# A change to a kernel

A Trainium2 kernel in Tile. Each change is traced through the code before it is run; then its result is given, and at the end why.

## The inputs

From the reference program:

~~~python
kernel_name = 'mk_conv_attn_hybrid_d2_conv_nhwc128_221a8e'
~~~

The reference program's inputs, by name, type and shape:

~~~text
x: float32 [4, 48, 48, 128]
L0_conv_in_proj_w: float32 [512, 128]
L0_conv_conv_w: float32 [256, 1, 3, 3]
L0_conv_conv_b: float32 [256]
L0_conv_x_proj_w: float32 [4, 40, 256]
L0_conv_dt_proj_w: float32 [4, 256, 8]
L0_conv_dt_proj_b: float32 [4, 256]
L0_conv_A_logs: float32 [1024, 16]
L0_conv_Ds: float32 [1024]
L0_conv_norm_g: float32 [256]
L0_conv_norm_b: float32 [256]
L0_conv_out_proj_w: float32 [128, 256]
L1_ffn_sigma: float32 [16]
L1_ffn_phi: float32 [4096, 16]
L1_ffn_M_u: float32 [4, 3, 128, 128]
L1_ffn_M_phi_plus: float32 [4, 16, 128, 128]
L1_ffn_M_phi_minus: float32 [4, 16, 128, 128]
L1_ffn_log_weights: float32 [4]
L1_ffn_gumbel: float32 [4]
~~~

## The kernel

This version passes the check below. Parts that the changes do not touch are left out, as marked.

~~~python
from contextlib import ExitStack
import concourse.bass as bass
import concourse.tile as tile
from concourse import mybir
from concourse.masks import make_identity
from concourse._compat import with_exitstack
F32 = mybir.dt.float32
AF = mybir.ActivationFunctionType
ALU = mybir.AluOpType
AX = mybir.AxisListType
PSUM = bass.MemoryType.PSUM
DRAM = bass.MemoryType.DRAM
P = 128
B, H, W, C = 4, 48, 48, 128
L = H * W
NJ = L // 256
D, NS, R, K = 256, 16, 8, 4
NH = D // P
CS = 384
SUB = 384
NT = L // P
G4, DL, C4, Q4 = 4, 32, 4, 4
# ... lines 23 to 31 stand in the diff
        self.es = ExitStack()
        for p, (bufs, space) in pools.items():
            setattr(self, p, self.es.enter_context(
                tc.tile_pool(name=f"{name}_{p}", bufs=bufs, side=side, space=space, reuse_waits="tile")))
    def close(self):
        self.es.close()
@with_exitstack
def hybrid_kernel(ctx: ExitStack, tc: tile.TileContext, a: dict, out: bass.AP):
    nc = tc.nc
    ctx.enter_context(tc.manual_schedule())
    wp = ctx.enter_context(tc.tile_pool(name="w", bufs=1, side="left"))
    keep = ctx.enter_context(tc.tile_pool(name="keep", bufs=1, side="left"))
    res = ctx.enter_context(tc.tile_pool(name="res", bufs=1, space=DRAM))
    dram = ctx.enter_context(tc.tile_pool(name="dram", bufs=3, space=DRAM))
    psm = ctx.enter_context(tc.tile_pool(name="psm", bufs=1, side="left", space=PSUM))
    ident = wp.tile([P, P], F32, name="ident")
    make_identity(nc, ident)
    mhalf = wp.tile([P, NT], F32, name="mhalf")
    nc.vector.memset(mhalf, -0.5)
    def load(name, shape, src):
        t = wp.tile(shape, F32, name=name)
        nc.scalar.dma_start(t, src)
# ... lines 54 to 59 left out
    A = load("A", [P, K, NH * G4, Q4], a["A_logs"])
# ... lines 61 to 63 left out
    owg = load("owg", [P, NH, C], a["out_proj_wT"].rearrange("(h p) c -> p h c", p=P))
    owb = wp.tile([P, NH, C], F32, name="owb")
# ... lines 66 to 70 left out
    dsum = wp.tile([P, NH], F32, name="dsum")
# ... lines 72 to 74 left out
    gmean = wp.tile([P, C // 4, 4], F32, name="gmean")
    nc.vector.memset(gmean, 0.25)
    nc.gpsimd.affine_select(gmean, gmean, pattern=[[-4, C // 4], [0, 4]], compare_op=ALU.is_ge,
                            fill=0.0, base=0, channel_multiplier=1)
    nc.gpsimd.affine_select(gmean, gmean, pattern=[[4, C // 4], [0, 4]], compare_op=ALU.is_ge,
                            fill=0.0, base=3, channel_multiplier=-1)
    gmean = gmean.rearrange("p g c -> p (g c)")
    dmean = wp.tile([P, P], F32, name="dmean")
    nc.vector.memset(dmean, 1.0 / D)
    nident = wp.tile([P, P], F32, name="nident")
    nc.vector.tensor_scalar_mul(nident, ident, -1.0)
    onerow = wp.tile([64, 1], F32, name="onerow")
    nc.vector.memset(onerow, 0.0)
    nc.gpsimd.affine_select(onerow, onerow, pattern=[[0, 1]], compare_op=ALU.not_equal, fill=1.0,
                            base=-R, channel_multiplier=1)
    spread = wp.tile([64, Q4, C4, DL], F32, name="spread")
    nc.vector.memset(spread, 0.0)
    nc.gpsimd.affine_select(spread, spread, pattern=[[-C4, Q4], [-1, C4], [0, DL]],
                            compare_op=ALU.not_equal, fill=1.0, base=-32, channel_multiplier=1)
    csum = wp.tile([P, DL], F32, name="csum")
    nc.vector.tensor_reduce(csum, ident.rearrange("p (c j) -> p j c", j=DL), AX.X, ALU.add)
    mone = wp.tile([P, 1], F32, name="mone")
    nc.vector.memset(mone, -1.0)
    shift = wp.tile([P, 1], F32, name="shift")
    nc.vector.memset(shift, -SHIFT)
# ... lines 100 to 130 stand in the diff
        st = pool.tile([P, L // SUB, 6], F32, tag="gst", name=f"gst{b}")
        g = pool.tile([P, 5], F32, tag="gg", name=f"gg{b}")
        mv = pool.tile([P, 2], F32, tag="gmv", name=f"gmv{b}")
        xT = pool.tile([P, L], F32, tag="xT", name=f"xT{b}")
        xpad = pool.tile([P, H + 2, W + 2], F32, tag="xpad", name=f"xpad{b}")
        nc.gpsimd.memset(xpad, 0.0)
        xc = xcs[b] = [keep.tile([P, H, W], F32, tag=f"xc{h}", name=f"xc{b}_{h}") for h in range(NH)]
        rows, parts = SUB // W, SUB // P
        def cols(i):
            return slice(i * SUB, (i + 1) * SUB)
        def enter(i):
            now = {}
            def pe():
                x = pool.tile([P, parts, C], F32, tag=f"tok{i % 2}", name=f"x{b}_{i}")
                nc.sync.dma_start(x, a["x"][b, cols(i)].rearrange("(i p) c -> p i c", p=P))
                now["ps"] = mm_tile(f"tr{b}_{i}")
                for t in range(parts):
                    nc.tensor.transpose(now["ps"][:, t * P:(t + 1) * P], x[:, t], ident)
            def rest():
                nc.vector.tensor_copy(xT[:, cols(i)], now["ps"][:, :SUB])
                nc.vector.bn_stats(st[:, i], xT[:, cols(i)])
                if i == L // SUB - 1:
                    nc.vector.bn_aggr(mv, st)
            tasks.append((pe, rest, False))
        def mean():
            now = {}
            def pe():
                now["ps"] = mm_tile(f"gm{b}")
                nc.tensor.matmul(now["ps"][:, 0:1], gmean, mv[:, 0:1], start=True, stop=True)
            def rest():
                nc.vector.tensor_copy(g[:, 0:1], now["ps"][:, 0:1])
                nc.vector.tensor_tensor(g[:, 1:2], mv[:, 0:1], g[:, 0:1], ALU.subtract)
                nc.vector.scalar_tensor_tensor(g[:, 2:3], g[:, 1:2], g[:, 1:2], mv[:, 1:2], ALU.mult, ALU.add)
            tasks.append((pe, rest, True))
        def var():
            now = {}
            def pe():
                now["ps"] = mm_tile(f"gv{b}")
                nc.tensor.matmul(now["ps"][:, 0:1], gmean, g[:, 2:3], start=True, stop=True)
            def rest():
                nc.vector.tensor_scalar_add(g[:, 3:4], now["ps"][:, 0:1], 1e-5)
                nc.gpsimd.tensor_tensor(g[:, 3:4], g[:, 3:4], mhalf[:, 0:1], ALU.pow)
                for i in range(L // SUB):
                    nc.vector.tensor_scalar(xT[:, cols(i)], xT[:, cols(i)], g[:, 0:1], g[:, 3:4],
                                            ALU.subtract, ALU.mult)
            tasks.append((pe, rest, True))
        def proj(h, i, z):
            now = {}
            def pe():
                now["ps"] = mm_tile(f"ip{b}_{h}_{i}_{z}")
                nc.tensor.matmul(now["ps"][:, :SUB], win[:, z * D + h * P:z * D + (h + 1) * P], xT[:, cols(i)],
                                 start=True, stop=True)
            def rest():
                if z:
                    t = pool.tile([P, SUB], F32, tag=f"z{i % 2}", name=f"z{b}_{h}_{i}")
                    nc.scalar.copy(t, now["ps"][:, :SUB])
                    nc.sync.dma_start(zs[h, :, cols(i)], t)
                    return
                nc.scalar.copy(xpad[:, 1 + i * rows:1 + (i + 1) * rows, 1:W + 1],
                               now["ps"][:, :SUB].rearrange("p (r w) -> p r w", w=W))
# ... lines 191 to 215 left out
    def start_y(b):
        yaccs[b] = [keep.tile([P, H, W], F32, tag=f"ya{h}", name=f"ya{b}_{h}") for h in range(NH)]
        for h in range(NH):
            nc.vector.tensor_scalar_mul(yaccs[b][h], xcs[b][h], dsum[:, h:h + 1])
    def in_order(t, k, lo, n):
        if k % 2 == 0:
            return t[:, lo // W:(lo + n) // W, :]
        return t.rearrange("p h w -> p w h")[:, lo // H:(lo + n) // H, :]
    def mm_tile(name):
        return psm.tile([P, 512], F32, tag="mm", name=name)
    class Chunk:
        def __init__(self, b, k, c):
            self.b, self.k, self.lo = b, k, c * CS
            self.name = f"{b}_{k}_{c}"
            self.bc, self.rep = {}, []
            self.rev = k >= 2
            self.first = c == (NCH - 1 if self.rev else 0)
            self.last = c == (0 if self.rev else NCH - 1)
        def scanned(self, g):
            if self.rev:
                return slice((g + 1) * CS - 1, g * CS - 1 if g else None, -1)
            return slice(g * CS, (g + 1) * CS)
        def prep(self, pool):
            k, name, xc = self.k, self.name, xcs[self.b]
            yield
            xd = self.xd = pool.xd.tile([64, CS], F32, tag="xd", name=f"xd{name}")
            bcd = self.bcd = dram.tile([32, CS], F32, tag="bcd", name=f"bcd{name}")
            ps = mm_tile(f"xp{name}")
            for h in range(NH):
                nc.tensor.matmul(ps[:64, :CS], xw[:, h, k, :], in_order(xc[h], k, self.lo, CS),
                                 start=(h == 0), stop=(h == NH - 1))
            yield 2 * CS
            nc.scalar.activation(xd, ps[:64, :CS], AF.Identity, bias=onerow)
            yield
            u, l = [pool.one.tile([P, NH, CS], F32, tag=f"tmp{v}", name=f"{v}{name}") for v in "ul"]
            re = pool.one.tile([P, NH, 2, CS], F32, tag="re", name=f"re{name}")
            for h in range(NH):
                ps = mm_tile(f"dt{name}_{h}")
                nc.tensor.matmul(ps[:, :CS], dtw[:, k, h * P:(h + 1) * P], xd[:R + 1], start=True, stop=True)
                yield CS
                nc.scalar.activation(re[:, h, 1], ps[:, :CS], AF.Abs)
                nc.scalar.activation(re[:, h, 0], ps[:, :CS], AF.Relu)
                if h == 0:
                    nc.sync.dma_start(bcd, xd[32:64])
                yield
            e = re[:, :, 1]
            yield 0
            nc.scalar.activation(e, e, AF.Exp, scale=-1.0)
            nc.scalar.activation(u, e, AF.Identity, bias=1.0)
            yield
# ... lines 266 to 278 stand in the diff
                ps = mm_tile(f"sp{name}_{h}")
                for i, (w, t) in enumerate(((ident, e[:, h]), (nident, u[:, h]), (ident, l[:, h]), (ident, re[:, h, 0]))):
                    nc.tensor.matmul(ps[:, :CS], w, t, start=(i == 0), stop=(i == 3))
                yield 4 * CS
                nc.scalar.copy(re[:, h, 0], ps[:, :CS])
                x = in_order(xc[h], k, self.lo, CS)
                w = x.shape[2]
                nc.vector.tensor_tensor(re[:, h, 1].rearrange("p (r w) -> p r w", w=w),
                                        ps[:, :CS].rearrange("p (r w) -> p r w", w=w), x, ALU.mult)
                if h == 1:
                    store(0)
                yield
            yield 0
            store(1)
            load(0)
            yield
            yield 0
            load(1)
            yield
        def fetch(self, i, pool):
            t = self.bc[i] = pool.one.tile([P, CS], F32, tag=f"bc{i}", name=f"bc{self.name}_{i}")
            for c in range(C4):
                nc.sync.dma_start(t[c * DL:(c + 1) * DL], self.bcd[4 * i + c].partition_broadcast(DL))
    class Unit:
# ... lines 303 to 306 left out
        def spread(self, ps):
            self.bt = ps.tile([P, 512], F32, tag="B", name=f"B{self.name}")
            nc.tensor.matmul(self.bt[:, :CS], spread[32:64, self.q].rearrange("p c j -> p (c j)"),
                             self.ch.xd[32:64], start=True, stop=True)
        def enter(self, pool):
            s = self.s = pool.tile([P, G4, CS], F32, tag="s", name=f"s{self.name}")
            bt = self.ch.bc[self.q] if self.pool else self.bt[:, :CS]
            eng = nc.gpsimd if self.pool else nc.vector
            eng.tensor_tensor(s, self.ch.rep[self.h][:, 1], bt.unsqueeze(1).to_broadcast([P, G4, CS]), ALU.mult)
        def scan(self, g, ps):
            ch = self.ch
            dA = ps.tile([P, 512], F32, tag="dA", name=f"dA{self.name}_{g}")
            nc.scalar.activation(dA[:, :CS], ch.rep[self.h][:, 0, g], AF.Exp,
                                 scale=A[:, ch.k, self.h * G4 + g, self.q:self.q + 1])
            s = self.s.rearrange("p g t -> p (g t)")[:, ch.scanned(g)]
            nc.vector.tensor_tensor_scan(s, dA[:, CS - 1::-1] if ch.rev else dA[:, :CS], s,
                                         0.0 if ch.first else carry[:, self.h, self.q, g:g + 1], ALU.mult, ALU.add)
        def times_c(self):
            ch = self.ch
            if not ch.last:
                end = 0 if ch.rev else CS - 1
                nc.gpsimd.tensor_copy(carry[:, self.h, self.q].unsqueeze(2), self.s[:, :, end:end + 1])
            nc.gpsimd.tensor_tensor(self.s, self.s, ch.bc[Q4 + self.q].unsqueeze(1).to_broadcast([P, G4, CS]), ALU.mult)
        def sum_c(self, ps):
# ... lines 331 to 333 left out
            for g in range(G4):
                nc.tensor.matmul(ch.y[g * DL:(g + 1) * DL, :CS], csum, self.s[:, g], start=(self.q == 0),
# ... lines 336 to 340 left out
    NCH = L // CS
    POOLED = ((0, 3), (1, 1), (1, 3))
    order = [(k, c) for k in range(K) for c in (range(NCH) if k < 2 else reversed(range(NCH)))]
# ... lines 344 to 360 left out
    def scans(b, chunks, preps, front, back, work, work_cols):
# ... lines 362 to 384 left out
        def refill(s, i):
            if 0 <= s < len(units) and s // len(quads) + 1 < len(chunks):
                u, nxt = units[s], chunks[s // len(quads) + 1]
# ... lines 388 to 426 left out
    def epilogue(b, T, pool, ps):
# ... lines 428 to 430 left out
        sq, zr = {}, {}
        nc.sync.dma_start(T, tokens(a["x"][b]))
        def center(i):
            J, m = blocks[i]
            at, n = slice(256 * J, 256 * (J + m)), 256 * m
            mu = ps.two.tile([P, 512], F32, tag="mu", name=f"mu{b}_{i}")
            for h in range(NH):
                nc.tensor.matmul(mu[:, :n], dmean, yf[h][:, at], start=(h == 0), stop=(h == NH - 1))
            sq[i] = pool.tile([P, NH, 512], F32, tag=f"esq{i % 2}", name=f"sq{b}_{i}")
            for h in range(NH):
                v = yf[h][:, at]
                nc.vector.tensor_tensor(v, v, mu[:, :n], ALU.subtract)
                nc.scalar.activation(sq[i][:, h, :n], v, AF.Square)
        def variance(i):
            J, m = blocks[i]
            for t in range(2 * m):
                for h in range(NH):
                    nc.tensor.matmul(var[:, 2 * J + t:2 * J + t + 1],
                                     sq[i][:, h, 256 * (t // 2) + t % 2:256 * (t // 2 + 1):2],
                                     dmean[:, 0:1], start=(h == 0), stop=(h == NH - 1))
        def gate(i):
            J, m = blocks[i]
            at, n = slice(256 * J, 256 * (J + m)), 256 * m
            zr[i] = pool.tile([P, NH, 512], F32, tag=f"zr{i % 2}", name=f"zr{b}_{i}")
            nc.sync.dma_start(zr[i][:, :, :n], zs[:, :, at].rearrange("h p t -> p h t"))
            nc.scalar.activation(zr[i][:, :, :n], zr[i][:, :, :n], AF.Silu)
            for h in range(NH):
                v = yf[h][:, at]
                nc.vector.tensor_tensor(v, v, zr[i][:, h, :n], ALU.mult)
        def project(i):
            J0, m = blocks[i]
            for J in range(J0, J0 + m):
                o = ps.two.tile([P, 2, 2, C], F32, tag="mu", name=f"op{b}_{J}")
                for f in range(2):
                    for h in range(NH):
                        nc.tensor.matmul(o[:, 0, f], yf[h][:, 256 * J + f:256 * (J + 1):2], owg[:, h],
                                         start=(h == 0), stop=(h == NH - 1))
                    for h in range(NH):
                        nc.tensor.matmul(o[:, 1, f], zr[i][:, h, 256 * (J - J0) + f:256 * (J - J0 + 1):2], owb[:, h],
                                         start=(h == 0), stop=(h == NH - 1))
                for f in range(2):
                    t = T[:, J, f]
                    nc.vector.scalar_tensor_tensor(t, o[:, 0, f], rd[:, 2 * J + f:2 * J + f + 1], t, ALU.mult, ALU.add)
                nc.vector.tensor_tensor(T[:, J], T[:, J], o[:, 1], ALU.add)
        n = len(blocks)
        for i in range(n + 1):
            if i < n:
                center(i)
            if i > 0:
                variance(i - 1)
        rd = pool.tile([P, NT], F32, tag="rd", name=f"rd{b}")
        nc.vector.tensor_scalar_add(rd, var[:, :NT], 1e-5)
        nc.gpsimd.tensor_tensor(rd, rd, mhalf, ALU.pow)
        for i in range(n + 1):
            if i < n:
                gate(i)
            if i > 0:
                project(i - 1)
        exp_ln()
    def attention(b, T, pool, ps):
# ... lines 491 to 497 stand in the diff
                    nc.tensor.transpose(p[:, f * P:(f + 1) * P], xn[:, J, f, :], ident)
                nc.scalar.copy(xnT[:, 256 * J:256 * (J + 1)], p[:, :256])
        sm = pool.one.tile([P, NT, len(chunks)], F32, tag="sm", name=f"sm{b}")
        po = [ps.pso.tile([P, 512], F32, tag=f"o{q}", name=f"o{b}_{q}") for q in range(len(chunks))]
        def values(i, e, q):
            lo, w = chunks[q]
            nc.tensor.matmul(po[q][:, :w], xn[:, i // 2, i % 2, :], e[:, lo:lo + w], start=(i == 0), stop=(i == NT - 1))
        e = None
        for i in range(NT + 1):
            nxt = pool.two.tile([P, L], F32, tag="e", name=f"e{b}_{i}") if i < NT else None
            for q, (lo, w) in enumerate(chunks):
                if i < NT:
                    p = ps.pss.tile([P, 512], F32, tag="s", name=f"s{b}_{i}_{q}")
                    nc.tensor.matmul(p[:, :w], xnT[:, i * P:(i + 1) * P], xnT[:, lo:lo + w], start=True, stop=True)
                    nc.scalar.activation(nxt[:, lo:lo + w], p[:, :w], AF.Exp, bias=shift, accum_out=sm[:, i, q:q + 1])
                if i > 0:
                    values(i - 1, e, q)
                yield
            e = nxt
        oT = pool.one.tile([P, L], F32, tag="oT", name=f"oT{b}")
        for q, (lo, w) in enumerate(chunks):
            if q % 2:
                nc.scalar.copy(oT[:, lo:lo + w], po[q][:, :w])
            else:
                nc.vector.tensor_copy(oT[:, lo:lo + w], po[q][:, :w])
        den = pool.one.tile([P, NT], F32, tag="den", name=f"den{b}")
        nc.vector.tensor_reduce(den, sm, AX.X, ALU.add)
        nc.vector.reciprocal(den, den)
        yield
        for i in range(0, NT, 2):
            p = ps.pss.tile([P, 512], F32, tag="s", name=f"otr{b}_{i}")
            for f in range(2):
                nc.tensor.transpose(p[:, f * P:(f + 1) * P], oT[:, (i + f) * P:(i + f + 1) * P], ident)
            for f in range(2):
# ... lines 532 to 540 stand in the diff
        m = one.tile([P, 2], F32, name="m")
        nc.vector.tensor_add(lg, lg, gu)
        nc.vector.tensor_reduce(m[:, 0:1], lg, AX.X, ALU.max)
        nc.vector.tensor_scalar(lg, lg, m[:, 0:1], None, ALU.subtract)
        nc.scalar.activation(lg, lg, AF.Exp)
        nc.vector.tensor_reduce(m[:, 0:1], lg, AX.X, ALU.add)
        nc.vector.reciprocal(m[:, 0:1], m[:, 0:1])
        nc.vector.tensor_scalar_mul(lg, lg, m[:, 0:1])
        nc.vector.tensor_reduce(m[:, 0:1], lg, AX.X, ALU.max)
        nc.vector.tensor_scalar(hard, lg, m[:, 0:1], None, ALU.is_equal)
        nc.vector.memset(m[:, 1:2], 1.0)
        for i in range(NF):
            nc.vector.tensor_tensor(hard[:, i:i + 1], hard[:, i:i + 1], m[:, 1:2], ALU.mult)
            nc.vector.tensor_tensor(m[:, 1:2], m[:, 1:2], hard[:, i:i + 1], ALU.subtract)
        nc.vector.tensor_sub(wts, hard, lg)
        nc.vector.tensor_add(wts, wts, lg)
        sg, quarter = [one.tile([P, KF], F32, name=n) for n in ("sg", "quarter")]
# ... lines 558 to 575 stand in the diff
                nc.sync.dma_start(t, a[src][:, k].rearrange("i d e -> d i e"))
            W = pool.two.tile([P, 2, NF, P], F32, tag="W", name=f"W{k}")
            for i in range(NF):
                nc.scalar.activation(W[:, 0, i], ident, AF.Copy, scale=ws[:, k, i:i + 1])
# ... lines 580 to 710 stand in the diff
    def run(tasks, lag):
        open_ = []
        for pe, rest, after in tasks:
            while open_ and (after or len(open_) == lag):
                open_.pop(0)()
            pe()
            open_.append(rest)
        for rest in open_:
            rest()
    def last(gen):
        for x in gen:
            pass
        return x
    turn = Stage(tc, "p", "left", one=(1, SB))
    begin0 = Stage(tc, "pp", "right", mm=(4, PSUM))
    run(prologue(0, turn.one, lambda name: begin0.mm.tile([P, 512], F32, tag="t", name=name)), 3)
    activate(0)
    turn.close()
    begin0.close()
# ... lines 730 to 735 stand in the diff
        if b == 0:
            work, cols = mixture(back, back), MIX_COLS
        else:
            work, cols = stu(b - 1, back, back), STU_COLS
        scans(b, *begun, front, back, work, cols)
        back.close()
        front.close()
        turn = Stage(tc, f"t{b}", "left", one=(1, SB))
        back = Stage(tc, f"a{b}", "right", one=(1, SB), two=(2, SB))
        T = back.one.tile([P, NJ, 2, C], F32, tag="T", name=f"T{b}")
        ps = Stage(tc, f"e{b}", "right", one=(1, PSUM), two=(3, PSUM))
        epilogue(b, T, turn.one, ps)
        ps.close()
        ps = Stage(tc, f"ap{b}", "right", pss=(2, PSUM), pso=(1, PSUM))
        tasks = prologue(b + 1, turn.one, mm_tile) if b + 1 < B else []
        parts = [f for pe, rest, _ in tasks for f in (pe, rest)]
        at = attention(b, T, back, ps)
        for i in range((NT + 1) * 5):
            next(at)
            if i % 4 < 3 and parts:
                parts.pop(0)()
        assert not parts
        turn.close()
        if b + 1 < B:
            activate(b + 1)
            front = Stage(tc, f"f{b + 1}", "left", one=(1, SB), xd=(3, SB), rep=(3, SB))
            pieces = begin_scans(b + 1, front)
        else:
            pieces = iter(())
        begun = None
        def piece():
            return next(pieces, begun) or begun
        for _ in at:
            begun = piece()
        for _ in begin_stu(b, T, back, ps):
            begun = piece()
        for x in pieces:
            begun = x or begun
        if b + 1 < B:
# ... lines 775 to 781 stand in the diff
def kernel(**inputs):
    import numpy as np
    import concourse.bacc as bacc
    from concourse.bass_utils import run_bass_kernel_spmd
    i = {n: np.asarray(v) for n, v in inputs.items()}
    l0, l1 = "L0_conv_", "L1_ffn_"
    xw = np.zeros((D, K, 64), np.float32)
# ... lines 789 to 796 stand in the diff
        "conv_w": i[l0 + "conv_w"].reshape(D, 9),
        "conv_b": i[l0 + "conv_b"],
        "x_proj_wT": xw,
        "dt_proj_wT": np.concatenate([i[l0 + "dt_proj_w"].transpose(2, 0, 1), i[l0 + "dt_proj_b"][None]]),
        "A_logs": i[l0 + "A_logs"].reshape(K, NH * G4, DL, Q4, C4).transpose(4, 2, 0, 1, 3).reshape(P, K, NH * G4, Q4),
        "Ds": i[l0 + "Ds"],
        "norm_g": i[l0 + "norm_g"],
        "norm_b": i[l0 + "norm_b"],
        "out_proj_wT": i[l0 + "out_proj_w"].T,
        "sigma": i[l1 + "sigma"],
        "phi": phi,
        "M_u": i[l1 + "M_u"],
        "M_phi_plus": i[l1 + "M_phi_plus"],
        "M_phi_minus": i[l1 + "M_phi_minus"],
        "log_weights": i[l1 + "log_weights"],
        "gumbel": i[l1 + "gumbel"],
# ... lines 813 to 815 left out
    for n, v in lay.items():
        arrays[f"in_{n}"] = v = np.ascontiguousarray(v)
        aps[n] = nc.dram_tensor(f"in_{n}", v.shape, mybir.dt.from_np(v.dtype), kind="ExternalInput").ap()
    out = nc.dram_tensor("out_0", (B, L, C), F32, kind="ExternalOutput").ap()
# ... lines 820 to 822 left out
    return r.results[0]["out_0"].reshape(B, H, W, C)
~~~

## The check

Each version is built for the chip and then run in the instruction-level simulator with its race detector on. The run must end, and the outputs must be finite and agree with the reference within bounds. A version can fail by a data race, a semaphore race, a deadlock, NaN or inf, wrong values, a read of memory that it has not written, or a refusal by the build. The simulator fills memory that was never written with NaN and refuses most reads of bytes that still belong to an earlier tile. Tile gives a tile its slot at its first write; tiles of one tag take their slots in the order in which the code first writes them, while other ready work may be reordered; a deadlock over slots is found when the kernel is built.

## Change 1, to the kernel above

~~~diff
--- before.py
+++ after.py
@@ -23,9 +23,11 @@
 KF = 16
 NF = 4
 LA = L // 2
-CONV = 288
-PLACE = [3, 2, 1, 0]
-BLOCKS = [(0, 288, 0, 144), (288, 576, 2, 0), (576, 864, 3, 0), (864, 1152, 3, 0)]
+LF = LA // 2
+NM = (LF + P - 1) // P
+KP = [min(P, LF - J * P) for J in range(NM)]
+SLOT = 2 * (LF + 1)
+BLOCKS = [(0, 128, 0, 72), (128, 256, 2, 16), (256, 384, 4, 32), (384, 512, 5, 0), (512, 576, 5, 0)]
 SHIFT = 55.0
 class Stage:
     def __init__(self, tc, name, side, **pools):
@@ -100,31 +102,26 @@
     carry = wp.tile([P, NH, Q4, G4], F32, name="carry")
     zs = res.tile([NH, P, L], F32, name="zd")
     td = res.tile([L, C], F32, name="td")
-    ud = res.tile([P, 2, LA + 1], F32, name="ud")
-    gd = res.tile([KF, P, 2, NF, C], F32, name="gd")
-    mud = res.tile([P, NF, 3, C], F32, name="mud")
+    ud = res.tile([P, 2 + L], F32, name="ud")
+    gd = res.tile([KF, P, 2, 2 * NF - 2, C], F32, name="gd")
+    mud = res.tile([P, 2 * NF - 2, 3, C], F32, name="mud")
+    fd = res.tile([KF, 3, 2, LF + P], F32, name="fd")
     def tokens(x):
         return x.rearrange("(J p f) c -> p J f c", p=P, f=2)
     def exp_ln():
         nc.scalar.preload_act_table_set("natural_log_exp_and_others")
-    def normed(t, dst, eps, pool, name):
-        n, m = NT, NT // 3
-        s = pool.tile([P, n], F32, tag="ln_s", name=f"ln_s{name}")
-        v = pool.tile([P, n], F32, tag="ln_v", name=f"ln_v{name}")
-        src, d3 = (x.rearrange("p J f c -> p (J f) c") for x in (t, dst))
-        for i in range(3):
-            at = slice(i * m, (i + 1) * m)
-            x, d, si, vi = src[:, at], d3[:, at], s[:, at], v[:, at]
-            sq = pool.tile([P, m, C], F32, tag="ln_sq", name=f"ln_sq{name}_{i}")
-            nc.vector.tensor_reduce(si, x, AX.X, ALU.add)
-            nc.vector.tensor_scalar_mul(si, si, 1.0 / C)
-            nc.vector.tensor_tensor(d, x, si.unsqueeze(2).to_broadcast([P, m, C]), ALU.subtract)
-            nc.scalar.activation(sq, d, AF.Square)
-            nc.vector.tensor_reduce(vi, sq, AX.X, ALU.add)
-            nc.vector.tensor_scalar(vi, vi, 1.0 / C, eps, ALU.mult, ALU.add)
-            nc.gpsimd.tensor_tensor(vi, vi, mhalf[:, :m], ALU.pow)
-            nc.vector.tensor_tensor(d, d, vi.unsqueeze(2).to_broadcast([P, m, C]), ALU.mult)
-            yield i
+    def normed_block(x, d, eps, pool, name):
+        k, m = x.shape[:2]
+        s, v = [pool.tile([P, NT], F32, tag=f"ln_{n}", name=f"ln_{n}{name}")[:k, :m] for n in "sv"]
+        sq = pool.tile([P, NT // 3, C], F32, tag="ln_sq", name=f"ln_sq{name}")[:k, :m]
+        nc.vector.tensor_reduce(s, x, AX.X, ALU.add)
+        nc.vector.tensor_scalar_mul(s, s, 1.0 / C)
+        nc.vector.tensor_tensor(d, x, s.unsqueeze(2).to_broadcast([k, m, C]), ALU.subtract)
+        nc.scalar.activation(sq, d, AF.Square)
+        nc.vector.tensor_reduce(v, sq, AX.X, ALU.add)
+        nc.vector.tensor_scalar(v, v, 1.0 / C, eps, ALU.mult, ALU.add)
+        nc.gpsimd.tensor_tensor(v, v, mhalf[:k, :m], ALU.pow)
+        nc.vector.tensor_tensor(d, d, v.unsqueeze(2).to_broadcast([k, m, C]), ALU.mult)
     xcs, yaccs, us = {}, {}, {}
     def prologue(b, pool, mm_tile):
         tasks = []
@@ -266,13 +263,14 @@
             yield 0
             nc.scalar.activation(l, u, AF.Ln)
             nc.scalar.activation(u, u, AF.Identity, bias=mone)
-            d = dram.tile([NH, 2, P, CS], F32, tag="dtdu", name=f"dtdud{name}")
+            d = dram.tile([NH, DL, 2, G4, CS], F32, tag="dtdu", name=f"dtdud{name}")
             def store(h):
-                nc.sync.dma_start(d[h].rearrange("s p t -> p s t"), re[:, h])
+                for g in range(G4):
+                    nc.sync.dma_start(d[h, :, :, g], re[g * DL:(g + 1) * DL, h])
             def load(h):
                 rep = pool.rep.tile([P, 2, G4, CS], F32, tag="rep", name=f"rep{name}_{h}")
                 for c in range(C4):
-                    nc.sync.dma_start(rep[c * DL:(c + 1) * DL], d[h].rearrange("s (g p) t -> p s g t", p=DL))
+                    nc.sync.dma_start(rep[c * DL:(c + 1) * DL], d[h])
                 self.rep.append(rep)
             yield
             for h in range(NH):
@@ -491,7 +489,9 @@
         chunks = [(lo, min(512, L - lo)) for lo in range(0, L, 512)]
         xn = pool.one.tile([P, NJ, 2, C], F32, tag="xn", name=f"xn{b}")
         xnT = pool.one.tile([P, L], F32, tag="xnT", name=f"xnT{b}")
-        for i in normed(T, xn, 1e-5, pool.two, f"a{b}"):
+        for i in range(3):
+            x, d = (t.rearrange("p J f c -> p (J f) c")[:, 6 * i:6 * i + 6] for t in (T, xn))
+            normed_block(x, d, 1e-5, pool.two, f"a{b}_{i}")
             for J in range(3 * i, 3 * i + 3):
                 p = ps.pss.tile([P, 512], F32, tag="s", name=f"xtr{b}_{J}")
                 for f in range(2):
@@ -532,9 +532,17 @@
                 t = T[:, i // 2, f, :]
                 nc.vector.scalar_tensor_tensor(t, p[:, f * P:(f + 1) * P], den[:, i + f:i + f + 1], t, ALU.mult, ALU.add)
             yield
-    MIX_COLS = KF * 2 * 2 * (3 + 2 + 1 + 1) * C
-    def mixture(pool, ps):
-        one = pool.one
+    MIX_COLS = KF * 2 * 2 * (6 + 3) * C
+    ws = wp.tile([P, KF, NF], F32, name="ws")
+    def weights(one):
+        ph = one.tile([KF, 2, 2, LF + P + 1], F32, name="ph")
+        nc.sync.dma_start(ph, a["phi"])
+        fc = one.tile([KF, 3, 2, LF + P], F32, name="fc")
+        n = LF + P
+        nc.vector.tensor_copy(fc[:, 0], ph[:, :, 0, :n])
+        nc.vector.tensor_sub(fc[:, 1], ph[:, :, 1, 1:], ph[:, :, 0, :n])
+        nc.vector.tensor_sub(fc[:, 2], ph[:, :, 1, :n], ph[:, :, 0, :n])
+        nc.sync.dma_start(fd, fc)
         lg, gu, hard, wts = [one.tile([P, NF], F32, name=n) for n in ("lg", "gu", "hard", "wts")]
         nc.sync.dma_start(lg, a["log_weights"].partition_broadcast(P))
         nc.sync.dma_start(gu, a["gumbel"].partition_broadcast(P))
@@ -558,18 +566,18 @@
         nc.sync.dma_start(sg, a["sigma"].partition_broadcast(P))
         nc.vector.memset(quarter, 0.25)
         nc.gpsimd.tensor_tensor(sg, sg, quarter, ALU.pow)
-        ws = one.tile([P, KF, NF], F32, name="ws")
         for i in range(NF):
             nc.vector.tensor_scalar_mul(ws[:, :, i], sg, wts[:, i:i + 1])
         mu = one.tile([P, NF, 3, C], F32, name="mu")
         nc.sync.dma_start(mu, a["M_u"].rearrange("i j d e -> d i j e"))
-        mum = one.tile([P, NF, 3, C], F32, name="mum")
-        for i in range(NF):
-            t = mum[:, PLACE[i]]
-            nc.vector.tensor_scalar_mul(t, mu[:, i], wts[:, i:i + 1])
-            if 0 < i < NF - 1:
-                nc.vector.tensor_tensor(t, t, mum[:, PLACE[i - 1]], ALU.add)
+        mum = one.tile([P, 2 * NF - 2, 3, C], F32, name="mum")
+        nc.vector.tensor_scalar_mul(mum[:, 5], mu[:, 0], wts[:, 0:1])
+        for i in range(1, NF):
+            nc.vector.tensor_scalar_mul(mum[:, 6 - 2 * i], mu[:, i], wts[:, i:i + 1])
+            if i < NF - 1:
+                nc.vector.tensor_tensor(mum[:, 5 - 2 * i], mum[:, 7 - 2 * i], mum[:, 6 - 2 * i], ALU.add)
         nc.sync.dma_start(mud, mum)
+    def mixture(pool, ps):
         for k in range(KF):
             M = [pool.two.tile([P, NF, C], F32, tag=f"M{j}", name=f"M{j}_{k}") for j in range(2)]
             for t, src in zip(M, ("M_phi_plus", "M_phi_minus")):
@@ -580,131 +588,172 @@
                 nc.scalar.activation(W[:, 1, i], nident, AF.Copy, scale=ws[:, k, i:i + 1])
             yield 0
             for q in range(2):
-                p = ps.psc.tile([P, NF, C], F32, tag="c", name=f"G{k}_{q}")
-                for i in range(NF):
-                    n = NF - 1 - i
-                    for j in range(2):
-                        if n:
-                            nc.tensor.matmul(p[:, 1:1 + n], W[:, q if j else 0, i],
-                                             M[j][:, i].unsqueeze(1).to_broadcast([P, n, C]),
-                                             start=(i == 0 and j == 0), stop=(i == NF - 2 and j == 1))
-                        else:
-                            nc.tensor.matmul(p[:, 0], W[:, q if j else 0, i], M[j][:, i],
-                                             start=(j == 0), stop=(j == 1))
-                        yield max(n, 1) * C
-                G = pool.two.tile([P, NF, C], F32, tag="Gm", name=f"Gm{k}_{q}")
-                nc.scalar.copy(G, p)
-                nc.sync.dma_start(gd[k, :, q], G)
+                G = pool.two.tile([P, 3, 2, C], F32, tag="Gm", name=f"Gm{k}_{q}")
+                for j in (1, 0):
+                    p = ps.psc.tile([P, 3, C], F32, tag="c", name=f"G{k}_{q}_{j}")
+                    for i in range(NF):
+                        n = NF - 1 - i if j else 1
+                        if i == (NF - 1 if j else 0):
+                            continue
+                        for t in range(2):
+                            nc.tensor.matmul(p[:, :n] if j else p[:, NF - 1 - i], W[:, q if t else 0, i],
+                                             M[t][:, i].unsqueeze(1).to_broadcast([P, n, C]) if j else M[t][:, i],
+                                             start=(t == 0 and (i == 0 or not j)),
+                                             stop=(t == 1 and (i == NF - 2 or not j)))
+                            yield n * C
+                    nc.scalar.copy(G[:, :, j], p)
+                nc.sync.dma_start(gd[k, :, q], G.rearrange("p s j c -> p (s j) c"))
     def begin_stu(b, T, pool, ps):
-        u = us[b] = keep.tile([P, NJ, 2, C], F32, tag="u", name=f"u{b}")
-        uT = pool.one.tile([P, 2, LA + 1], F32, tag="uT", name=f"uT{b}")
+        u = keep.tile([P, NM, 4, C], F32, tag="u", name=f"u{b}")
+        sums = keep.tile([P, NM, 2, C], F32, tag="us", name=f"us{b}")
+        us[b] = u, sums
         nc.sync.dma_start(tokens(td), T)
-        nc.vector.memset(uT[:, :, 0:1], 0.0)
-        for i in normed(T, u, 1e-5, pool.two, f"u{b}"):
+        t = pool.one.tile([P, NM, 4, C], F32, tag="tu", name=f"tu{b}")
+        whole = L // 512
+        nc.sync.dma_start(t[:, :whole], td[:512 * whole].rearrange("(J p j) c -> p J j c", p=P, j=4))
+        nc.sync.dma_start(t[:KP[-1], whole], td[512 * whole:].rearrange("(p j) c -> p j c", j=4))
+        uT = pool.one.tile([P, 2 + L], F32, tag="uT", name=f"uT{b}")
+        nc.vector.memset(uT[:, 0:2], 0.0)
+        yield
+        for J in range(NM):
+            k = KP[J]
+            normed_block(t[:k, J], u[:k, J], 1e-5, pool.two, f"u{b}_{J}")
+            nc.vector.tensor_tensor(sums[:k, J], u[:k, J, 0:2], u[:k, J, 2:4], ALU.add)
             yield
-            for J in range(3 * i, 3 * i + 3):
-                p = ps.pss.tile([P, 512], F32, tag="s", name=f"utr{b}_{J}")
-                for f in range(2):
-                    nc.tensor.transpose(p[:, f * P:(f + 1) * P], u[:, J, f, :], ident)
-                nc.scalar.copy(uT[:, :, 1 + J * P:1 + (J + 1) * P], p[:, :256].rearrange("c (f p) -> c f p", f=2))
+            p = ps.pss.tile([P, 512], F32, tag="s", name=f"utr{b}_{J}")
+            for j in range(4):
+                nc.tensor.transpose(p[:, j * k:(j + 1) * k], u[:k, J, j], ident[:k, :k])
+            nc.scalar.copy(uT[:, 2 + 512 * J:2 + 512 * J + 4 * k].rearrange("c (p j) -> c j p", j=4),
+                           p[:, :4 * k].rearrange("c (j p) -> c j p", j=4))
         nc.sync.dma_start(ud, uT)
-    STU_COLS = sum(2 * ((3 + 2 * KF) * (hi - lo + extra) + hi - lo)
-                   + 4 * KF * sum(hi - max(lo, J * P) for J in range((hi + P - 1) // P)) for lo, hi, s, extra in BLOCKS)
+    STU_COLS = sum(KF * 12 * sum(hi - max(lo, J * P) for J in range((hi + P - 1) // P))
+                   + (2 * KF + 3) * 4 * (hi - lo + extra) + 4 * (hi - lo) for lo, hi, place, extra in BLOCKS)
     def stu(b, pool, ps):
-        u = us[b]
-        items = [(blk, f, k) for blk in BLOCKS for f in range(2) for k in range(KF)]
-        tts, Gs, U, now, slots, nxt = {}, {}, {}, {}, {}, [0]
-        def by_parity(x, lo, f):
-            return x.rearrange("(i p f) c -> p i f c", p=96, f=2)[:, lo // 96:(lo + CONV) // 96, f]
-        def fetch(n):
-            while nxt[0] < len(items):
-                i = nxt[0]
-                (lo, hi, s, extra), f, k = items[i]
+        u, sums = us[b]
+        items = [(blk, k) for blk in BLOCKS for k in range(KF)]
+        tts, Gs, Q, U, now, nxt = {}, {}, {}, {}, {}, [0]
+        def slots(n):
+            (lo, hi, place, extra), k = items[n]
+            m = min(3, SLOT // (2 * (hi + 1)))
+            return [range(i, min(i + m, 3)) for i in range(0, 3, m)]
+        order = [(n, cs) for n in range(len(items)) for cs in slots(n)]
+        def fetch(n, c):
+            held = next(i for i, (j, cs) in enumerate(order) if j == n and c in cs)
+            while nxt[0] < min(held + 4, len(order)):
+                i, cs = order[nxt[0]]
+                (lo, hi, place, extra), k = items[i]
                 w = hi + 1
-                slots[i] = 1 if 2 * w <= LA + 2 else 2
-                if sum(slots[j] for j in range(n, i + 1)) > 4:
-                    break
-                ts = [pool.four.tile([P, LA + 2], F32, tag="tt", name=f"tt{b}_{i}_{j}") for j in range(slots[i])]
-                tts[i] = [ts[0][:, :w], ts[0][:, w:2 * w] if slots[i] == 1 else ts[1][:, :w]]
-                for q in range(2):
-                    row = a["phi"][k, q]
-                    nc.sync.dma_start(tts[i][q], bass.AP(row.tensor, row.offset + LA + 1 - w, [[1, P], [1, w]]))
+                t = pool.four.tile([P, SLOT], F32, tag="tt", name=f"tt{b}_{i}_{cs[0]}")
+                t = t[:, :2 * len(cs) * w].rearrange("p (e i) -> p e i", i=w)
+                row = fd[k, cs[0], 0]
+                nc.sync.dma_start(t, bass.AP(row.tensor, row.offset + LF - hi,
+                                             [[1, P], [LF + P, 2 * len(cs)], [1, w]]))
+                for x in cs:
+                    tts[i, x] = t[:, 2 * (x - cs[0]):2 * (x - cs[0]) + 2]
                 nxt[0] += 1
         def fetch_G(n):
             if n < len(items):
-                (lo, hi, s, extra), f, k = items[n]
+                (lo, hi, place, extra), k = items[n]
                 m = 2 if extra else 1
                 Gs[n] = pool.two.tile([P, 2, 2, C], F32, tag="G", name=f"G{b}_{n}")
-                nc.sync.dma_start(Gs[n][:, :, :m], gd[k, :, :, s:s + m])
-        def conv(n, q):
-            (lo, hi, s, extra), f, k = items[n]
-            g = (f + q) % 2
-            back = 1 if (q == 1 and f == 0) else 0
-            p = ps.psc.tile([P, 512], F32, tag="c", name=f"cv{b}_{n}_{q}")
+                nc.sync.dma_start(Gs[n][:, :, :m], gd[k, :, :, place:place + m])
+        def conv(n, c, g):
+            (lo, hi, place, extra), k = items[n]
+            w = hi - lo
+            first = lo - (g == 1 and c != 1)
+            nw = hi - first
+            t = tts[n, c]
+            p = ps.psc.tile([P, 512], F32, tag="c", name=f"cv{b}_{n}_{c}_{g}")
+            p2 = p[:, :2 * nw].rearrange("p (e m) -> p e m", e=2)
             nb = (hi + P - 1) // P
             for J in range(nb):
-                at = max(lo, J * P)
-                end = J * P + back - 1
-                nc.tensor.matmul(p[:, at - lo:CONV], u[:, J, g, :],
-                                 tts[n][q][:, hi - 1 - at + J * P + back:end if end >= 0 else None:-1],
+                at, kp = max(first, J * P) if J else first, KP[J]
+                end = J * P - 1
+                x = (sums[:kp, J, g], u[:kp, J, 2 + g], u[:kp, J, g])[c]
+                nc.tensor.matmul(p2[:, :, at - first:], x, t[:kp, :, hi - 1 - at + J * P:end if end >= 0 else None:-1],
                                  start=(J == 0), stop=(J == nb - 1))
                 if J < nb - 1:
-                    yield hi - at
-            U[n, q] = pool.two.tile([P, CONV], F32, tag=f"U{q}", name=f"U{b}_{n}_{q}")
-            nc.scalar.copy(U[n, q], p[:, :CONV])
-            yield hi - at
+                    yield 2 * (hi - at)
+            if c == 0:
+                if g == 0:
+                    U[n] = pool.two.tile([P, 8 * P], F32, tag="U", name=f"U{b}_{n}")[:, :8 * w].rearrange(
+                        "p (i m) -> p i m", i=8)
+                Q[g] = pool.one.tile([P, 2 * (P + 1)], F32, tag=f"Q{g}", name=f"Q{b}_{n}_{g}")[:, :2 * nw]
+                nc.scalar.copy(Q[g], p[:, :2 * nw])
+            else:
+                if g == 0:
+                    dst, src, q = U[n][:, c - 1::6], p[:, :2 * w], Q[g]
+                elif c == 1:
+                    dst, src = U[n][:, 2:6:3], p[:, :2 * w]
+                    q = Q[g].rearrange("p (e m) -> p e m", e=2)[:, :, 1:]
+                else:
+                    dst, src, q = U[n][:, 3:5], p[:, 1:1 + 2 * w], Q[g][:, 1:1 + 2 * w]
+                src, q = [x if len(x.shape) == 3 else x.rearrange("p (e m) -> p e m", e=2) for x in (src, q)]
+                nc.vector.tensor_tensor(dst, src, q, ALU.add)
+            yield 2 * (hi - at)
         def begin(n):
-            (lo, hi, s, extra), f, k = items[n]
+            (lo, hi, place, extra), k = items[n]
             m = 2 if extra else 1
-            if f == 0:
-                now["x"] = pool.one.tile([P, 2, CONV + 1], F32, tag="ux", name=f"ux{b}_{n}")
-                nc.sync.dma_start(now["x"], ud[:, :, lo:hi + 1])
-                now["mu"] = pool.one.tile([P, 2, 3, C], F32, tag="mue", name=f"mue{b}_{n}")
-                nc.sync.dma_start(now["mu"][:, :m], mud[:, s:s + m])
-            now["T", n] = pool.two.tile([96, CONV // 96, C], F32, tag="res", name=f"res{b}_{n}")
-            nc.sync.dma_start(now["T", n], by_parity(td, lo, f))
+            now["x"] = pool.one.tile([P, 2 + 512], F32, tag="ux", name=f"ux{b}_{n}")
+            nc.sync.dma_start(now["x"][:, :2 + 4 * (hi - lo)], ud[:, 4 * lo:4 * hi + 2])
+            now["mu"] = pool.one.tile([P, 2, 3, C], F32, tag="mue", name=f"mue{b}_{n}")
+            nc.sync.dma_start(now["mu"][:, :m], mud[:, place:place + m])
+            now["T", n] = pool.two.tile([P, 4, C], F32, tag="res", name=f"res{b}_{n}")
+            nc.sync.dma_start(now["T", n][:hi - lo], td[4 * lo:4 * hi].rearrange("(p j) c -> p j c", j=4))
+        def parts(w, extra):
+            return ((w, 1), (extra, 0)) if extra else ((w, 0),)
         def ar(n):
-            (lo, hi, s, extra), f, k = items[n]
-            p = now["p"] = ps.psp.tile([P, 512], F32, tag="p", name=f"pr{b}_{n}")
-            for i, w in enumerate((CONV, extra) if extra else (CONV,)):
+            (lo, hi, place, extra), k = items[n]
+            w = hi - lo
+            p = ps.psp.tile([P, 512], F32, tag="p", name=f"pr{b}_{n}")
+            now["p"] = p = p[:, :4 * w].rearrange("p (f r m) -> p f r m", f=2, r=2)
+            for i, (v, x) in enumerate(parts(w, extra)):
                 for j in range(3):
-                    g, back = (f + j) % 2, (j + 1 - f) // 2
-                    nc.tensor.matmul(p[:, :w], now["mu"][:, 1 - i if extra else 0, j, :], now["x"][:, g, 1 - back:1 - back + w],
+                    src = now["x"][:, 2 - j:2 - j + 4 * w].rearrange("p (m r f) -> p f r m", f=2, r=2)
+                    nc.tensor.matmul(p[:, :, :, :v], now["mu"][:, x, j, :], src[:, :, :, :v],
                                      start=(i == 0 and j == 0), stop=False)
-            yield 3 * (CONV + extra)
+            yield 3 * 4 * (w + extra)
         def project(n):
-            (lo, hi, s, extra), f, k = items[n]
+            (lo, hi, place, extra), k = items[n]
+            w = hi - lo
+            p = now["p"].rearrange("p f r m -> p (f r) m")
             for q in range(2):
-                for i, w in reversed(list(enumerate((CONV, extra) if extra else (CONV,)))):
-                    nc.tensor.matmul(now["p"][:, :w], Gs[n][:, q, 1 - i if extra else 0, :], U[n, q][:, :w], start=False,
-                                     stop=(k == KF - 1 and q == 1 and i == 0))
-                yield CONV + extra
+                for v, x in reversed(parts(w, extra)):
+                    nc.tensor.matmul(p[:, :, :v], Gs[n][:, q, x, :], U[n][:, 4 * q:4 * q + 4, :v], start=False,
+                                     stop=(k == KF - 1 and q == 1 and v == w))
+                yield 4 * (w + extra)
             if k == KF - 1:
-                now["o"] = pool.one.tile([P, CONV], F32, tag="o", name=f"o{b}_{n}")
-                nc.scalar.copy(now["o"], now["p"][:, :CONV])
+                now["o"] = pool.one.tile([P, 512], F32, tag="o", name=f"o{b}_{n}")
+                nc.scalar.copy(now["o"][:, :4 * w], now["p"].rearrange("p f r m -> p (f r m)"))
         def end(n):
-            (lo, hi, s, extra), f, k = items[n]
-            p = ps.psc.tile([P, 512], F32, tag="c", name=f"ot{b}_{n}")
-            for i in range(CONV // 96):
-                nc.tensor.transpose(p[:96, i * P:(i + 1) * P], now["o"][:, i * 96:(i + 1) * 96], ident)
-            t = now.pop(("T", n - KF + 1))
-            nc.vector.tensor_tensor(t, t, p[:96, :CONV // 96 * C].rearrange("p (i c) -> p i c", c=C), ALU.add)
-            nc.sync.dma_start(by_parity(out[b], lo, f), t)
-            yield CONV
-        fetch(0)
-        for n, (_, f, k) in enumerate(items):
+            (lo, hi, place, extra), k = items[n]
+            w = hi - lo
+            p = ps.psc.tile([P, 4, C], F32, tag="c", name=f"ot{b}_{n}")
+            for f in range(2):
+                for r in range(2):
+                    i = 2 * f + r
+                    nc.tensor.transpose(p[:w, 2 * r + f], now["o"][:, i * w:(i + 1) * w], ident)
+            t = now.pop(("T", n - KF + 1))[:w]
+            nc.vector.tensor_tensor(t, t, p[:w], ALU.add)
+            nc.sync.dma_start(out[b, 4 * lo:4 * hi].rearrange("(p j) c -> p j c", j=4), t)
+            yield 4 * w
+        fetch(0, 0)
+        for n, (_, k) in enumerate(items):
             if k == 0:
                 begin(n)
-            yield from conv(n, 0)
-            fetch(n)
-            if n > 0:
-                yield from project(n - 1)
-            fetch_G(n)
-            yield from conv(n, 1)
-            if k == 0 and n > 0:
-                yield from end(n - 1)
-            if k == 0:
-                yield from ar(n)
+            for c in range(3):
+                for g in range(2):
+                    yield from conv(n, c, g)
+                    fetch(n, c)
+                    if (c, g) == (0, 1) and n > 0:
+                        yield from project(n - 1)
+                        fetch_G(n)
+                    elif n == 0 and (c, g) == (0, 0):
+                        fetch_G(0)
+                    if (c, g) == (1, 1) and k == 0:
+                        if n > 0:
+                            yield from end(n - 1)
+                        yield from ar(n)
         yield from project(len(items) - 1)
         yield from end(len(items) - 1)
     SB = bass.MemoryType.SB
@@ -730,6 +779,9 @@
     front = Stage(tc, "f0", "left", one=(1, SB), xd=(3, SB), rep=(3, SB))
     begun = last(begin_scans(0, front))
     start_y(0)
+    once = Stage(tc, "once", "right", one=(1, SB))
+    weights(once.one)
+    once.close()
     for b in range(B):
         back = Stage(tc, f"b{b}", "right", s=(6, SB), one=(1, SB), two=(2, SB), four=(4, SB),
                      psa=(2, PSUM), psy=(1, PSUM), psB=(1, PSUM), psc=(2, PSUM), psp=(1, PSUM))
@@ -775,7 +827,7 @@
             start_y(b + 1)
         ps.close()
         back.close()
-    back = Stage(tc, "end", "right", one=(1, SB), two=(2, SB), four=(4, SB), psc=(2, PSUM), psp=(1, PSUM))
+    back = Stage(tc, "end", "right", one=(1, SB), two=(2, SB), four=(4, SB), psc=(4, PSUM), psp=(1, PSUM))
     for _ in stu(B - 1, back, back):
         pass
     back.close()
@@ -789,8 +841,8 @@
     xp = i[l0 + "x_proj_w"].transpose(2, 0, 1)
     xw[:, :, :R] = xp[:, :, :R]
     xw[:, :, 32:] = xp[:, :, R:]
-    phi = np.zeros((KF, 2, LA + P), np.float32)
-    phi[:, :, :LA] = i[l1 + "phi"][:L].reshape(LA, 2, KF).transpose(2, 1, 0)[:, :, ::-1]
+    phi = np.zeros((KF, 2, 2, LF + P + 1), np.float32)
+    phi[..., :LF] = i[l1 + "phi"][:L].reshape(LF, 2, 2, KF).transpose(3, 2, 1, 0)[..., ::-1]
     lay = {
         "x": i["x"].reshape(B, L, C),
         "in_proj_wT": i[l0 + "in_proj_w"].T,
~~~

### Trace

**Step 1. Inventory of hunks.**
- Constants: LF=576, NM=5, KP=[128,128,128,128,64], SLOT=1154, five BLOCKS in quarter-rate units.
- `ud`, `gd`, `mud` reshaped; new DRAM tile `fd`.
- `normed` becomes `normed_block`, same tags `ln_s`, `ln_v`, `ln_sq`.
- Chunk: `dtdu` DRAM layout changes, with a four-way store and a plain load.
- `weights` split out of `mixture`; `ws` moves to `wp`; six `mum` rows.
- `mixture`: two `c` banks per q; `Gm` is [P,3,2,C].
- `begin_stu`: 4-token layout, tags `u`, `us`, `tu`, `uT`.
- `stu`: three filters, tags `tt`, `U`, `Q0`, `Q1`, `ux`, `mue`, `res`, `o`.
- Driver: `once` stage; `end` stage psc=4. Host: `phi` is [16,2,2,705].

**Step 2. dtdu.** `d[h, :, :, g]` is [32,2,384] and takes `re[g*DL:(g+1)*DL, h]`, also [32,2,384]. `d[h]` is [32,2,4,384] and so is `rep[c*DL:(c+1)*DL]`. Row g*32+p lands at p, g, as the old `(g p)` gave. The partition step sits in dim 0. All four g are stored before the load.

**Step 3. Filters.** Host `phi[k,f,r,x]` holds tap m=575-x, zero from x=576. `ph[:, :, 1, 1:]` is 704 wide and means tap m-1. So c=0 is H0, c=1 is z⁻¹H1-H0, c=2 is H1-H0. `(sums, u[2+g], u[g])[c]` gives H0(x0+x1), then x1, then x0. Adding Q yields y0=H0x0+z⁻¹H1x1 and y1=H0x1+H1x0, the right identities. `fc` has all three rows written before `dma_start(fd, fc)`.

**Step 4. Toeplitz reads.** The offset is LF-hi and the largest index LF-hi+127+hi=703, inside 704. Widths: hi=128 gives m=3 and 6·129=774; hi=256 gives m=2 and 1028; hi=384, 512, 576 give m=1, the last 1154=SLOT. All fit.
First trip, g=1, c=0, lo=0: first=-1, at=-1, slice `hi::-1` has 129 elements and nw=129. Tap -1-p lies in the zeros. Middle, lo=256, J=1, first=255: at=255, start index 383-255+128=256, end 127, 129 elements, matching nw. Last, lo=512, J=4, kp=64: at=512, indices 575 to 512, 64 elements in columns 1:65 when first=511. J=0 covers all of p2 with start, so later J accumulate on written columns.

**Step 5. U placement.** `project` reads index 4q+2f+r. g=0: e=0 goes to 0,1 and e=1 to 6,7; `c-1::6` gives 0,6 and 1,7. g=1: e=0 goes to 2,3; e=1 is delayed one half-rate step, so y0 goes to 5 and y1 at m-1 to 4. `2:6:3` is 2,5. For c=2 the flat range 1:1+2w takes e=0 from m=lo, then e=1 from position w+1, which is m=lo-1. That is exactly the delay. Each add has one PSUM input and one SBUF input. All eight rows are written before `project(n)`.

**Step 6. Weights by place.** mum: 5=i0, 4=i1, 3=i0+i1, 2=i2, 1=i0+i1+i2, 0=i3. Blocks: place 0 with extra 72, place 2 with extra 16 (to 144), place 4 with extra 32 (to 288), then 5. The old thresholds of 144, 288 and 576 half-rate units agree: the last two were block ends. In `mixture`, j=1 accumulates slots 0..2 to sums of 3, 2, 1 terms; j=0 puts i at NF-1-i. Does repeated start in one bank hurt for j=0? Each pair ends before the next start, and the Trainium skill's PSUM page says start clears bits, not data. No harm.

**Step 7. ar, project, end.** `ux` columns 2-j+4m+2r+f give token t-j; width 4w+2 ≤ 514. The p tile holds 512 columns, one bank. ar runs the full part first with start, so the extra part accumulates. end transposes i=2f+r into slot 2r+f, matching `(p j)`. The last block transposes into 64 partitions, and `t[:w]` is 64.

**Step 8. Slots.** `fetch` keeps held..held+3, four `tt` slots. Tile held+3 takes the slot of held-1, whose last conv is already issued. fetch(0,0) loads 0..3 before the first conv. G, U and res have two buffers and their readers from n-2 are issued. Q and ux have one, rewritten only after their readers. psp: `project(n-1)` copies to `o` before `ar(n)`. No cycle appears.

**Step 9. Unwritten rows.** u, sums and t at J=4 are written for 64 partitions and read with `:k` or `:kp`. uT columns 0:2 are zeroed and the rest written to 2+2048+256=2306. td is written from T before its reads.

**Step 10. Column count.** STU_COLS omits the extra column when first=lo-1: 4·16·(1+1+2+3+4)=704 short. Could `scans` leave work undone? Its lines are left out. The passing `mixture` has a copy and a DMA after its last yield, with an exact count, so `scans` likely runs its work to the end. MIX_COLS: 36C per k, exact.

**Step 11. fd ordering.** `bass.AP(row.tensor, ...)` now names a DRAM tile, not an input. The write is in `weights`, the first read a whole batch later. Reuse of the memory of `fc` waits for that DMA, which orders later work even if the hand-built AP carried less tracking. Only residual risk remains.

**Step 12. SBUF space.** Growth: u+sums +6144, tu +10240, ws +256. Stage a: T, xn, xnT, oT 36864; uT 9248; tu 10240; sm and den 480; e 18432; ln 6528; total 81792. Keep: 36864+10240+5120=52224. Front: rep 36864, xd 4608, tmp and re 12288, bc six tiles 9216 (q 1, 3 and four C rows), total 62976. wp: printed parts about 7.4 KB, inferred weights about 8.4 KB. The sum is about 212.8 KB against about 212,800 bytes. This is very close. Left-out lines decide wp and how many bc tiles exist, so the total cannot be formed. The stu stage is similar: s 36864, tt 18560, U 8192, G 4096, res 4096, mue 3072, Q 2112, ux 2080, o 2048, total 81120. PSUM: 7+1 banks as before; `end` uses 5+1.

**Step 13. Weighing.** Arithmetic, shapes, slots and order close. The riskiest new access is the overlapping read of `fd`, closed by `row.offset + LF - hi` with width LF+P. The main residue is space, a build refusal, then the fd tracking. The forecast is a pass with some doubt on space.

Verdict before the run: it passes the check (chance of passing: 73 in 100).

### Result

The version passed the check. It also gave the right result on a Trainium2 chip.

## Why change 1 passed

A near version read memory that it had not written, or went out of bounds:

~~~text
RuntimeError: Attempt to read data for psum tensor cv0_0_0_1_8635 (id: 1331) accessed memory that's potentially conflicting with
  - o0_2_7735 (line 501, id: 1179)
~~~

From that version to this one:

~~~diff
--- before.py
+++ after.py
@@ -668,5 +668,5 @@
             nb = (hi + P - 1) // P
             for J in range(nb):
-                at, kp = max(first, J * P), KP[J]
+                at, kp = max(first, J * P) if J else first, KP[J]
                 end = J * P - 1
                 x = (sums[:kp, J, g], u[:kp, J, 2 + g], u[:kp, J, g])[c]
~~~

The fragile place is the first block's delayed convolution. For lo=0, g=1, c=0 or 2, `first` is -1 and nw is 129. The near version took `at = max(first, J * P)`, which is 0, so the J=0 matmul wrote only `p2[:, :, 1:]`. Columns 0 and 129 of the bank stayed unwritten.

Its message names `cv0_0_0_1` (batch 0, item 0, c=0, g=1) and bytes still belonging to `o0_2`, an attention output tile. The reader is likely `nc.scalar.copy(Q[g], p[:, :2 * nw])`, which takes all 258 columns. Tile c=2, g=1 would also be read at column 129 (not run).

`at, kp = max(first, J * P) if J else first, KP[J]` gives at=-1. The slice becomes `hi::-1`, 129 elements over indices 128 to 0, so both e rows are full. Index 128 lands at LF+p, in the zeros of `phi`, so the extra column is a true zero.

Blocks with lo≥128 have first≥127, so both forms agree there. The deciding rule, that the simulator refuses most reads of an earlier tile's bytes, comes from the check's description and the message; the missing columns come from the code.

The trace in hindsight. The forecast was right. Step 4 decided it: it ran g=1, c=0, lo=0 and found "first=-1, at=-1, slice `hi::-1` has 129 elements", equal to nw, with J=0 covering the bank before later J accumulate. Step 5 closed the shifted reads that need that column. Step 13 ranked the `fd` read as riskiest, while the near version broke on the column of step 4. Step 10's inference about `scans` and step 12's wp share rested on left-out lines; step 11's ordering through reuse of `fc` was a guess. The pass settles that the build finds space, the 704-column undercount loses no work, and the simulator reports no race on `fd`; the chip run gave the right result.

To carry over. When a tile gains a leading halo column (`first = lo - 1`), check that the first accumulating matmul starts at `first` even when that is -1 in the lo=0 block, because a clamp to 0 leaves columns that the full-width copy reads. Check too that the extra source index lands in zero padding.
